# A change to a kernel

A Trainium2 kernel in raw Bass. Each change is traced through the code before it is run; then its result is given, and at the end why.

## The inputs

From the reference program:

~~~python
kernel_name = 'mk_seq_postln_d2_jaxref_r4_341c7e'
~~~

The reference program's inputs, by name, type and shape:

~~~text
L0_attn_x: float32 [4, 512, 512]
L0_attn_qk_w: float32 [512, 512]
L0_attn_vg_w: float32 [1024, 512]
L0_attn_o_w: float32 [512, 512]
L0_attn_a_w: float32 [16, 512]
L0_attn_b_w: float32 [16, 512]
L0_attn_b_bias: float32 [16]
L0_attn_beta_bias: float32 [16]
L0_attn_A_log: float32 [16]
L0_attn_dt_bias: float32 [16]
L0_attn_q_conv_w: float32 [256, 1, 4]
L0_attn_k_conv_w: float32 [256, 1, 4]
L0_attn_v_conv_w: float32 [512, 1, 4]
L0_ffn_gate_weight: float32 [8, 512]
L0_ffn_gate_up_weights: float32 [8, 704, 512]
L0_ffn_down_weights: float32 [8, 512, 352]
L0_ffn_shared_gate_up: float32 [1408, 512]
L0_ffn_shared_down: float32 [512, 704]
L1_attn_in_proj_w: float32 [2048, 512]
L1_attn_conv_w: float32 [1024, 4]
L1_attn_conv_b: float32 [1024]
L1_attn_x_proj_w: float32 [160, 1024]
L1_attn_dt_proj_w: float32 [1024, 128]
L1_attn_dt_proj_b: float32 [1024]
L1_attn_A_log: float32 [1024, 16]
L1_attn_D: float32 [1024]
L1_attn_out_proj_w: float32 [512, 1024]
L1_ffn_W_up: float32 [2048, 512]
L1_ffn_W_gate: float32 [2048, 512]
L1_ffn_W_down: float32 [512, 2048]
~~~

## The kernel

This version passes the check below. Parts that the changes do not touch are left out, as marked.

~~~python
from contextlib import ExitStack
import numpy as np
import concourse.bass as bass
from concourse import mybir
F32 = mybir.dt.float32
F32R = mybir.dt.float32r
U32 = mybir.dt.uint32
ALU = mybir.AluOpType
ACT = mybir.ActivationFunctionType
AX_X = mybir.AxisListType.X
ds = bass.ds
P = 128
B, T, D = 4, 512, 512
KT = D // P
# ... lines 15 to 26 left out
DI, NS, DTR = 1024, 16, 128
NDT = DI // P
# ... lines 29 to 42 left out
def build(nc, a, out):
    ctx = ExitStack()
    with ctx:
# ... lines 46 to 52 left out
        def rview(at, size, pat=None, **kw):
# ... lines 54 to 75 left out
        def view(at, size, pat=None, **kw):
# ... lines 77 to 117 left out
        c0 = [0]
# ... lines 119 to 134 left out
        mamd = const(NDT)
        malog = const(NDT * NS).rearrange("p (c n) -> p c n", c=NDT)
# ... lines 137 to 140 left out
        negA2 = sb("negA2", [P, NDT * NS])
# ... lines 142 to 144 left out
        psum = ctx.enter_context(nc.psum_tensor("psum", [P, 8, 512], F32))
# ... lines 146 to 150 left out
        names = """consts xload wload conv_mm first_ok conv_ok qs_ok vs_ok g_mm g_free g_out vt_out ab_mm gt_mm
        gt_a gt_d gt_row sq_ok nrm_mm std_ok rinv_ok bc_mm bc_used ab_used dch ach pch ini
        kx_ok g1_mm g_ev m_out m_in t_out t_in v_in pt_ok vb_ok
        kx2_ok qx_ok tx_ok ax_ok kt_mm kdx_ok ks_mm r_ok tr_mm vn_ok st_mm s_ok o_mm o_ok
        osq_ok ostd_ok on_ok o_out ol_in gl_in xl_in ot_mm on2 y_mm x_ok
# ... lines 156 to 162 stand in the diff
        s = {n: sem(n) for n in names}
        lnsq = tmpA[:]
        lnstd = dec[:, 0:2].rearrange("p a t -> p (a t)")
        lnrs = dec[:, 2:4].rearrange("p a t -> p (a t)")
        ot = view(17664, 2048, "p (t c) -> p t c", t=KT)
# ... lines 168 to 186 left out
        xpw = view(8192, NDT * (DTR + 2 * NS), "p (k m) -> p k m", k=NDT)
        dtw = view(9472, DI)
        cw = view(10496, 2048, "p (s w) -> p s w", s=2)
        xdt = view(12544, 512)
        bcs = view(13056, 512)
        xs = view(13568, 8192, "p (s c t) -> p s c t", s=2, c=NDT)
# ... lines 193 to 219 left out
        def ln_act(act, q):
            square_act(act, q)
            root_act(act, q)
        def square_act(act, q):
            act.wait_ge(s["ln_c"], q + 1)
            nc.scalar.activation(lnsq, x[:, :, (q % B) * T:(q % B + 1) * T], ACT.Square).then_inc(s["ln_sq"], 1)
        def root_act(act, q):
            act.wait_ge(s["ln_var"], q + 1)
            nc.scalar.activation(lnstd, psum[:, 7], ACT.Sqrt, bias=epsc[:, 1:2]).then_inc(s["ln_std"], 1)
        def ln_dve(dve, q):
            center_dve(dve, q)
            scale_dve(dve, q)
        def center_dve(dve, q):
            v = nc.vector
            xb = x[:, :, (q % B) * T:(q % B + 1) * T]
            dve.wait_ge(s["ln_mean"], q + 1)
            v.tensor_tensor(xb, xb, psum[:, 7].unsqueeze(1).broadcast_to([P, KT, T]), ALU.subtract).then_inc(s["ln_c"], 1)
        def scale_dve(dve, q):
            v = nc.vector
            xb = x[:, :, (q % B) * T:(q % B + 1) * T]
            dve.wait_ge(s["ln_std"], q + 1)
            v.reciprocal(lnrs, lnstd).then_inc(s["ln_c2"], 1)
            dve.wait_ge(s["ln_c2"], q + 1)
            v.tensor_tensor(xb, xb, lnrs.unsqueeze(1).broadcast_to([P, KT, T]), ALU.mult).then_inc(s["ln_done"], 1)
        def ln_pe(pe, q):
            mean_pe(pe, q)
            var_pe(pe, q)
        def mean_pe(pe, q):
            mm = nc.tensor.matmul
            pe.wait_ge(s["x_ok"], q + 1)
            xb = x[:, :, (q % B) * T:(q % B + 1) * T]
            for k in range(KT):
                ins = mm(psum[:, 7], onesd[:], xb[:, k], start=(k == 0), stop=(k == KT - 1))
            ins.then_inc(s["ln_mean"], 1)
        def var_pe(pe, q):
            mm = nc.tensor.matmul
            pe.wait_ge(s["ln_sq"], q + 1)
            for k in range(KT):
                ins = mm(psum[:, 7], onesd[:], lnsq[:, k], start=(k == 0), stop=(k == KT - 1))
            ins.then_inc(s["ln_var"], 1)
        block = ctx.enter_context(nc.Block())
        def moe_sync(sp):
# ... lines 262 to 265 left out
                        sp.wait_ge(s["f_gs"], n + 1)
                        sp.dma_start(gu[:, u], a["gu0"][ds(4 * g + u, 1)].rearrange("o p w -> p (o w)")).then_inc(s[f"f_gin{u}"], 16)
                        sp.wait_ge(s["f_ds"], n + 1)
                        sp.dma_start(dn[:, u], a["dn0"][ds(4 * g + u, 1)].rearrange("o p w -> p (o w)")).then_inc(s[f"f_din{u}"], 16)
# ... lines 270 to 281 stand in the diff
            sp.dma_start(dtw, a["dtw"]).then_inc(s["xw_in"], 16)
            def load(kind, b, i):
                n = slot_of(kind, b) + i
                sp.wait_ge(s["cw_used"], n + 1)
                src = a["inw"][:, i + 4 * (kind == "z")] if kind != "out" else a["outw"][:, i]
                sp.dma_start(cw[:, n % 2], src).then_inc(s[f"cw_in{n % 2}"], 16)
            def store_bc(b):
                sp.wait_ge(s["xd_ok"], 2 * b + 1)
                sp.dma_start(bc_scr[b], bcs[0:2 * NS]).then_inc(s["bc_out"], 16)
                sp.wait_ge(s["bc_out"], 16 * (b + 1))
            def fill_bc(f):
                if f >= 2:
                    sp.wait_ge(s["hc_ok"], 4 * (f - 1))
                for w in range(2):
                    n0 = w * NS + 2 * (f % 8)
                    sp.dma_start(BC[:, f % 2, w].rearrange("p n t -> p (n t)"),
                                 bc_scr[f // 16, n0:n0 + 2].rearrange("n t -> (n t)").partition_broadcast(P)
                                 ).then_inc(s[f"bc_in{f % 2}"], 16)
            for i in range(4):
                load("x", 0, i)
            store_bc(0)
# ... lines 303 to 317 stand in the diff
                    if ITS * b + it + 1 < ITS * B:
                        fill_bc(ITS * b + it + 1)
            for i in range(1, 4):
                load("z", B - 1, i)
            for i in range(4):
                load("out", B - 1, i)
# ... lines 324 to 333 left out
        def moe_pool(pool):
# ... lines 335 to 337 left out
            pool.sem_inc(s["f_m1"], 2)
            pool.sem_inc(s["f_act"], 2)
            with pool.Fori(0, B * NC0 // 2) as h:
                for u in range(2):
# ... lines 342 to 344 left out
                    nc.gpsimd.tensor_tensor(hm[:, u], hs[:, u], hu[:, u], ALU.mult).then_inc(s["f_m1"], 1)
# ... lines 346 to 348 left out
                    nc.gpsimd.tensor_tensor(ha[:, u], hm[:, u], hc[:, u], ALU.mult).then_inc(s["f_act"], 1)
        def scan_pool(pool):
            for b in range(B):
                for it in range(ITS):
                    h, f = it // 8, ITS * b + it
                    if it % 8 == 0:
                        pool.wait_ge(s["du_ok"], 2 * b + h + 1)
                    pool.wait_ge(s[f"bc_in{f % 2}"], 32 * (f // 2 + 1))
                    for q in range(4):
                        k, j = 4 * f + q, 4 * h + 2 * (q % 2)
                        pool.wait_ge(s["red_mm"], k + 1)
                        nc.gpsimd.tensor_tensor(dB[:, q], du[:, j:j + 2],
                                                BC[:, f % 2, 0, q // 2].unsqueeze(1).broadcast_to([P, 2, T]),
                                                ALU.mult).then_inc(s["db_ok"], 1)
        def ternary_pool(pool):
            pool.sem_inc(s["t_act"], 2)
            with pool.Fori(0, B * NC1 // 2) as h:
                for u in range(2):
# ... lines 367 to 370 left out
                    nc.gpsimd.tensor_tensor(ta[:, u], ts[:, u], tu[:, u], ALU.mult).then_inc(s["t_act"], 1)
        def route_act(act, b):
# ... lines 373 to 377 left out
            nc.scalar.copy(cbh[0:E, b], psum[0:E, 7]).then_inc(s["cb_ok"], 1)
        def moe_act(act):
            act.sem_inc(s["f_s"], 1)
            act.sem_inc(s["f_up"], 1)
            act.sem_inc(s["f_cb"], 1)
            def evac(n, u):
# ... lines 384 to 387 left out
                nc.scalar.copy(hu[:, u % 2], psum[:, 5]).then_inc(s["f_up"], 1)
                act.wait_ge(s["f_c"], n + 5)
                act.wait_ge(s["f_act"], n + 1)
                nc.scalar.copy(hc[:, u % 2], psum[:, 6]).then_inc(s["f_cb"], 1)
                act.wait_ge(s["f_act"], n + 3)
                act.wait_ge(s["f_du"], n + 3)
                nc.scalar.copy(hah[:, u % 2], ha[:, u % 2]).then_inc(s["f_hh"], 1)
            def round_x(b):
                if b >= 2:
                    act.wait_ge(s["y_mm"], B + b - 1)
                nc.scalar.copy(xh[:, b % 2], x[:, :, b * T:(b + 1) * T]).then_inc(s["xh_ok"], 1)
            act.wait_ge(s["ln_done"], B)
            round_x(0)
            for b in range(B):
                for u in range(4):
# ... lines 403 to 405 left out
                    if u == 2 and b:
                        ln_act(act, B + b - 1)
# ... lines 408 to 410 left out
            ln_act(act, 2 * B - 1)
        def scan_act(act):
            act.sem_inc(s["dt_ok"], 2)
# ... lines 414 to 417 left out
            def first_tap(b, c):
                act.wait_ge(s["c_mm"], NDT * b + c + 1)
                if b and c < 2:
                    act.wait_ge(s["sp_f"], 2 * b)
                if c >= 2:
                    act.wait_ge(s["c_sil"], NDT * b + c - 1)
                nc.scalar.activation(cacc[:, c % 2], psum[:, 4 + c % 2], ACT.Identity, scale=mamc[:, c, 3:4],
                                     bias=mamc[:, c, 4:5]).then_inc(s["c_first"], 1)
# ... lines 426 to 442 stand in the diff
                    act.wait_ge(s["sp_f"], 2 * b + h)
                ch.link(nc.scalar.activation(spe, dt[:, b % 2, 4 * h:4 * h + 4].rearrange("p c t -> p (c t)"), ACT.Abs))
                nc.scalar.activation(spe, spe, ACT.Exp, scale=-1.0).then_inc(s["sp_a"], 1)
            def log_half(b, h):
                act.wait_ge(s["sp_d"], 2 * b + h + 1)
                nc.scalar.activation(spu, spu, ACT.Ln).then_inc(s["sp_a"], 1)
            def decays(b, it, q):
                h, k = it // 8, 4 * (ITS * b + it) + q
                if it % 8 == 0 and q == 0:
                    act.wait_ge(s["sp_f"], 2 * b + h + 1)
                act.wait_ge(s["sc"], 2 * k + 2)
                n = 2 * (it % 8) + q // 2
                for i in range(2):
                    j = 4 * h + 2 * (q % 2) + i
                    ins = nc.scalar.activation(dA[:, q % 2, i], dt[:, b % 2, j], ACT.Exp, scale=negA2[:, j * NS + n:j * NS + n + 1])
                ins.then_inc(s["da_ok"], 1)
            def sums_out(b, h):
                act.wait_ge(s["red_mm"], 4 + 4 * (ITS * b + 8 * h + 8))
                for i in range(4):
                    nc.scalar.copy(dt[:, b % 2, 4 * h + i], psum[:, i]).then_inc(s["ys_ok"], 1)
            for c in range(NDT + 1):
                if c < NDT:
# ... lines 465 to 509 stand in the diff
            act.sem_inc(s["t_up"], 1)
            act.wait_ge(s["ln_done"], 3 * B)
            for w in range(2):
                act.wait_ge(s["tw_in"], 16)
# ... lines 514 to 524 left out
            def evac(n, u):
# ... lines 526 to 532 left out
                nc.scalar.copy(tah[u], ta[:, u % 2]).then_inc(s["th_ok"], 1)
            for b in range(B):
# ... lines 535 to 537 left out
                nc.scalar.copy(txh, x[:, :, b * T:(b + 1) * T]).then_inc(s["xh_ok"], 1)
# ... lines 539 to 548 left out
        def route_dve(dve, b, ch):
# ... lines 550 to 565 left out
            v.tensor_tensor(r_m1, r_m0, r_inv.unsqueeze(2).broadcast_to([P, 4, E]), ALU.mult).then_inc(s["rt_d"], 1)
# ... lines 567 to 570 left out
        def residual_only(dve, q):
            xb = x[:, :, (q % B) * T:(q % B + 1) * T]
            dve.wait_ge(s["y_mm"], q + 1)
            nc.vector.tensor_tensor(xb, xb, psum[:, 0:4], ALU.add).then_inc(s["x_ok"], 1)
# ... lines 575 to 623 left out
        def residual_dve(dve, q):
            xb = x[:, :, (q % B) * T:(q % B + 1) * T]
            dve.wait_ge(s["y_mm"], q + 1)
            nc.vector.tensor_tensor(xb, xb, psum[:, 0:4], ALU.add).then_inc(s["x_ok"], 1)
            dve.wait_ge(s["x_ok"], q + 1)
            ln_dve(dve, q)
        def scan_dve(dve):
            v = nc.vector
            ch = Chain(dve, s["dch2"])
            dve.sem_inc(s["c_ok"], 2)
            dve.sem_inc(s["sc"], 4)
            def conv(b, c):
                dve.wait_ge(s["c_first"], NDT * b + c + 1)
                o, ps = cacc[:, c % 2], psum[:, 4 + c % 2]
                for j in (1, 2, 3):
                    ins = v.scalar_tensor_tensor(out=o[:, j:], in0=ps[:, 0:T - j], scalar=mamc[:, c, 3 - j:4 - j],
                                                 in1=o[:, j:], op0=ALU.mult, op1=ALU.add)
                    if j < 3:
                        ch.link(ins)
                ins.then_inc(s["c_ok"], 1)
            def log1p_parts(b, h):
                dve.wait_ge(s["sp_a"], 4 * b + 2 * h + 1)
                ch.link(v.tensor_scalar(spu, spe, 1.0, None, ALU.add))
                v.scalar_tensor_tensor(out=spe, in0=spu, scalar=-1.0, in1=spe, op0=ALU.add, op1=ALU.subtract).then_inc(s["sp_d"], 1)
            def softplus(b, h):
                d = dt[:, b % 2, 4 * h:4 * h + 4].rearrange("p c t -> p (c t)")
                dve.wait_ge(s["sp_d"], 2 * b + h + 1)
                dve.wait_ge(s["sp_a"], 4 * b + 2 * h + 2)
                ch.link(v.tensor_tensor(spu, spu, spe, ALU.subtract))
                v.scalar_tensor_tensor(out=d, in0=d, scalar=0.0, in1=spu, op0=ALU.max, op1=ALU.add).then_inc(s["sp_f"], 1)
            def times_dt(b, h):
                dve.wait_ge(s["sp_f"], 2 * b + h + 1)
                dve.wait_ge(s["c_sil"], NDT * b + 4 * h + 4)
                v.tensor_tensor(du[:, 4 * h:4 * h + 4], dt[:, b % 2, 4 * h:4 * h + 4], xs[:, b % 2, 4 * h:4 * h + 4],
                                ALU.mult).then_inc(s["du_ok"], 1)
            def scan(b, it, q):
                k = 4 * (ITS * b + it) + q
                dve.wait_ge(s["da_ok"], k + 1)
                dve.wait_ge(s["db_ok"], k + 1)
                for i in range(2):
                    v.tensor_tensor_scan(dB[:, q, i], dA[:, q % 2, i], dB[:, q, i], 0.0, ALU.mult, ALU.add).then_inc(s["sc"], 1)
                if k:
                    times_c(k - 1)
            def times_c(k):
                f, q = k // 4, k % 4
                if q == 0:
                    dve.wait_ge(s[f"bc_in{f % 2}"], 32 * (f // 2 + 1))
                dve.wait_ge(s["sc"], 4 + 2 * k + 2)
# ... lines 672 to 688 stand in the diff
                log1p_parts(0, h)
                softplus(0, h)
# ... lines 691 to 735 stand in the diff
            v = nc.vector
            ch = Chain(dve, s["dch3"])
            dve.wait_ge(s["sum_mm"], 1)
            ch.link(v.tensor_reduce(tsc[:, 6:9], psum[:, 7, 0:6].rearrange("p (w h) -> p w h", h=2), AX_X, ALU.add))
            ch.link(v.tensor_scalar(tsc[:, 6:9], tsc[:, 6:9], D / (F1 * D), EPS_T, ALU.mult, ALU.add))
            ch.link(v.tensor_scalar(tsc[:, 9:12], tsc[:, 6:9], -1.0, None, ALU.mult))
            ch.link(v.tensor_scalar(tsc[:, 12:15], tsc[:, 6:9], 0.5, None, ALU.mult))
            ch.link(v.tensor_scalar(tsc[:, 6:9], tsc[:, 6:9], -0.5, None, ALU.mult))
            dve.sem_inc(s["sc_ok"], 1)
# ... lines 745 to 751 left out
            dve.sem_inc(s["tq_ok"], 1)
# ... lines 753 to 755 left out
            def residual(b):
                q = 3 * B + b
                xb = x[:, :, b * T:(b + 1) * T]
                dve.wait_ge(s["y_mm"], q + 1)
                v.scalar_tensor_tensor(out=xb, in0=psum[:, 0:4], scalar=tsc[:, 11:12], in1=xb, op0=ALU.mult,
                                       op1=ALU.add).then_inc(s["x_ok"], 1)
# ... lines 762 to 776 left out
            dve.wait_ge(s["x_ok"], 4 * B)
# ... lines 778 to 790 left out
        def moe_pe(pe):
            mm = nc.tensor.matmul
            R = lambda v: v
            for b in range(B):
# ... lines 795 to 824 left out
                for u in range(4):
# ... lines 826 to 829 left out
                    if u == 1:
                        pe.wait_ge(s["x_ok"], B + b)
# ... lines 832 to 841 left out
                pe.drain().then_inc(s["y_mm"], 1)
            ln_pe(pe, 2 * B - 1)
        def scan_pe(pe):
            mm = nc.tensor.matmul
            pe.wait_ge(s["xw_in"], 32)
            def proj(kind, b, c, bank, done):
                n = slot_of(kind, b) + c // 2
                pe.wait_ge(s[f"cw_in{n % 2}"], 16 * (n // 2 + 1))
                for k in range(KT):
                    at = ((c % 2) * KT + k) * P
                    ins = mm(psum[:, bank], cw[:, n % 2, at:at + P], x[:, k, b * T:(b + 1) * T], start=(k == 0), stop=(k == KT - 1))
                ins.then_inc(s[done], 1)
                if c % 2:
                    pe.wait_ge(s[done], NDT * b + c + 1)
                    pe.sem_inc(s["cw_used"], 1)
            def x_tile(b, c):
                if b:
                    if c < 2:
                        pe.wait_ge(s["dt_ok"], 2 + NDT * b)
                        if b >= 2:
                            pe.wait_ge(s["z_ok"], NDT * (b - 1))
                else:
                    pe.wait_ge(s["ln_done"], B + 1)
# ... lines 865 to 883 stand in the diff
            def sums(b, it, q):
                h, k = it // 8, 4 * (ITS * b + it) + q
                n = 2 * (it % 8) + q // 2
                if n == 0 and (b or h):
                    pe.wait_ge(s["ys_ok"], 4 * (2 * b + h))
                pe.wait_ge(s["hc_ok"], k + 1)
                for i in range(2):
                    ins = mm(psum[:, 2 * (q % 2) + i], ident, dB[:, q, i], start=(n == 0), stop=(n == NS - 1))
                ins.then_inc(s["red_mm"], 1)
            def z_tile(b, c):
                if c < 2:
                    pe.wait_ge(s["dt_ok"], 2 + NDT * min(b + 2, B))
                else:
# ... lines 897 to 966 stand in the diff
        def ternary_pe(pe):
            mm = nc.tensor.matmul
            pe.wait_ge(s["ab_ok"], 6)
            mm(psum[:, 7, 0:6], onesd[:], tsc[:, 0:6], start=True, stop=True).then_inc(s["sum_mm"], 1)
            pe.wait_ge(s["tq_ok"], 1)
            R = lambda v: v
            for b in range(B):
# ... lines 974 to 981 left out
                for c in range(NC1):
# ... lines 983 to 990 left out
                    if c == 2:
                        pe.wait_ge(s["x_ok"], 3 * B + b)
# ... lines 993 to 1000 left out
                pe.drain().then_inc(s["y_mm"], 1)
# ... lines 1002 to 1052 left out
        def _(pool):
# ... lines 1054 to 1060 left out
            def expand(dst, src, i, done):
                nc.gpsimd.tensor_tensor(dst.rearrange("p l (h j) -> p l h j", h=8),
                                        src[:, :, ds(i * CH, CH)].unsqueeze(2).broadcast_to([P, TL, 8, CH]),
                                        bmask.unsqueeze(1).unsqueeze(3).broadcast_to([P, TL, 8, CH]),
                                        ALU.mult).then_inc(done, 1)
# ... lines 1066 to 1084 left out
        def _(act):
            ch = Chain(act, s["ach"])
            act.wait_ge(s["ini"], 4)
            act.sem_inc(s["o_ok"], 1)
            act.wait_ge(s["consts"], 16)
            act.sem_inc(s["g_free"], 2)
# ... lines 1091 to 1137 left out
            with act.Fori(0, NCH // 2) as half:
                for u in range(2):
                    c = 2 * half
                    act.wait_ge(s["tr_mm"], c + u + 1)
                    nc.scalar.copy(Vn[:, u], psum[:, 1, 0:256].rearrange("p (l v) -> p l v", l=TL)).then_inc(s["vn_ok"], 1)
# ... lines 1143 to 1161 left out
        def _(dve):
# ... lines 1163 to 1165 left out
            dve.sem_inc(s["conv_ok"], 2)
            dve.sem_inc(s["f_gs"], 4)
            dve.sem_inc(s["f_ds"], 4)
            dve.sem_inc(s["f_hl"], 2)
            dve.sem_inc(s["tl_ok"], 2)
            dve.sem_inc(s["bc_used"], 4)
            dve.sem_inc(s["ab_used"], 2)
            dve.sem_inc(s["g_ev"], 2)
            dve.sem_inc(s["kdx_ok"], 1)
            for b in range(B):
# ... lines 1176 to 1189 left out
                v.tensor_scalar(uu, e, 1.0, None, ALU.add).then_inc(s["gt_d"], 1)
# ... lines 1191 to 1194 left out
                v.scalar_tensor_tensor(out=tmpA[0:H, 0], in0=tmpA[0:H, 0], scalar=0.0, in1=ln, op0=ALU.max,
                                       op1=ALU.add).then_inc(s["gt_d"], 1)
# ... lines 1197 to 1199 left out
                for i in range(4):
                    dve.wait_ge(s["bc_mm"], 4 * b + i + 1)
                    dst = KQ[:, 1 - i // 2, (i % 2) * B + b]
                    v.scalar_tensor_tensor(out=dst, in0=qks[:, i], scalar=SCALE if i < 2 else 1.0,
                                           in1=psum[:, (i + 1) % 2], op0=ALU.mult, op1=ALU.mult).then_inc(s["bc_used"], 1)
                dve.wait_ge(s["bc_used"], 4 + 4 * (b + 1))
                for hg in range(HG):
# ... lines 1207 to 1225 left out
                    v.tensor_tensor(LTB[:, l], LTB[:, l], pb, ALU.mult).then_inc(s["ab_used"], 1)
            dve.wait_ge(s["ab_used"], 2 + 2 * B)
            with dve.Fori(0, NCH // 2) as half:
                for u in range(2):
# ... lines 1230 to 1233 left out
                    v.tensor_tensor(AT[:, :, ds((c + u) * CH, CH)], g[:, :, CH:2 * CH], LT[:, :, ds((c + u) * CH, CH)],
                                    ALU.mult).then_inc(s["g_ev"], 1)
# ... lines 1236 to 1245 left out
            dve.sem_inc(s["pt_ok"], 1)
# ... lines 1247 to 1249 left out
            def expand(dst, src, i, done):
                v.tensor_tensor(dst.rearrange("p l (h j) -> p l h j", h=8),
                                src[:, :, ds(i * CH, CH)].unsqueeze(2).broadcast_to([P, TL, 8, CH]),
                                bmask.unsqueeze(1).unsqueeze(3).broadcast_to([P, TL, 8, CH]), ALU.mult).then_inc(done, 1)
            v.memset(S[:, 0], 0.0).then_inc(s["s_ok"], 1)
            with dve.Fori(0, NCH // 2) as half:
                for u in range(2):
# ... lines 1257 to 1263 left out
                    v.tensor_tensor(R[:, u], p1, nbg[:, :, ds(i, 1)].broadcast_to([P, TL, DV]), ALU.mult).then_inc(s["dvx"], 1)
                    dve.wait_ge(s["dvx"], 2 * i + 1)
                    v.tensor_tensor(R[:, u], R[:, u], V[:, :, ds(i, 1), :].rearrange("p l o v -> p l (o v)"), ALU.add).then_inc(s["r_ok"], 1)
                    dve.wait_ge(s["kt_mm"], i + 1)
                    v.tensor_tensor(KDX[:, u], psum[:, 4:6].rearrange("p s (l m) -> p (s l) m", m=P),
                                    dcol[:, :, ds(i, 1)].broadcast_to([P, TL, P]), ALU.mult).then_inc(s["kdx_ok"], 1)
                    dve.wait_ge(s["s_ok"], i + 1)
                    v.tensor_tensor(S1, S[:, u], gC[:, :, ds(i, 1)].broadcast_to([P, TL, DV]), ALU.mult).then_inc(s["dvx"], 1)
                    dve.wait_ge(s["dvx"], 2 * i + 2)
                    dve.wait_ge(s["st_mm"], i + 1)
                    v.tensor_tensor(S[:, 1 - u], S1, psum[:, 2, 0:256].rearrange("p (l v) -> p l v", l=TL),
                                    ALU.add).then_inc(s["s_ok"], 1)
            dve.wait_ge(s["osq_ok"], 1)
            dve.wait_ge(s["s_ok"], 1 + NCH)
            v.tensor_reduce(tmpA[:, 0, 0:256].rearrange("p (l c) -> p l c", l=TL), osq, AX_X, ALU.add).then_inc(s["ostd_ok"], 1)
            dve.wait_ge(s["ostd_ok"], 2)
            ch.link(v.reciprocal(tmpA[:, 2, 0:256], tmpA[:, 1, 0:256]))
            v.tensor_tensor(O, O, tmpA[:, 2, 0:256].rearrange("p (l c) -> p l c", l=TL).unsqueeze(3).broadcast_to([P, TL, NCH, DV]),
                            ALU.mult).then_inc(s["on_ok"], 1)
            dve.wait_ge(s["xl_in"], 32)
            for b in range(B):
                dve.wait_ge(s["ol_in"], 32 * (b + 1))
                for j in range(4):
                    dve.wait_ge(s["ot_mm"], 4 * b + j + 1)
                    v.tensor_tensor(on[:, j], psum[:, 4 + j % 2], gl[:, j], ALU.mult).then_inc(s["on2"], 1)
                xb = x[:, :, b * T:(b + 1) * T]
                dve.wait_ge(s["y_mm"], b + 1)
                v.tensor_tensor(xb, xb, psum[:, 0:4], ALU.add).then_inc(s["x_ok"], 1)
                dve.wait_ge(s["x_ok"], b + 1)
# ... lines 1293 to 1302 left out
        def _(pe):
# ... lines 1304 to 1306 left out
            pe.sem_inc(s["g1_mm"], 2)
            pe.sem_inc(s["o_mm"], 2)
            if STAGE >= 2:
                pe.sem_inc(s["f_c"], 4)
                pe.sem_inc(s["f_du"], 4)
                pe.sem_inc(s["cw_used"], 2)
                pe.sem_inc(s["red_mm"], 4)
                pe.sem_inc(s["t_dn"], 4)
            for b in range(B):
                pe.wait_ge(s["xload"], 64)
                xb = xin[:, :, b * T:(b + 1) * T]
# ... lines 1318 to 1394 left out
            for b in range(B):
# ... lines 1396 to 1404 left out
                if b:
                    pe.wait_ge(s["x_ok"], b)
# ... lines 1407 to 1409 left out
                ins.then_inc(s["y_mm"], 1)
# ... lines 1411 to 1421 left out
def kernel(**inp):
# ... lines 1423 to 1429 left out
    def lhs(w):
        return np.ascontiguousarray(w.T.reshape(w.shape[1] // P, P, w.shape[0]).transpose(1, 0, 2))
# ... lines 1432 to 1447 left out
    conv = np.concatenate([g["L0_attn_q_conv_w"], g["L0_attn_k_conv_w"], g["L0_attn_v_conv_w"]])[:, 0]
# ... lines 1449 to 1454 left out
    mamd = g["L1_attn_D"].reshape(NDT, P).T
    malog = g["L1_attn_A_log"].reshape(NDT, P, NS).transpose(1, 0, 2)
    cst = np.concatenate([flat(np.ascontiguousarray(v)) for v in (
        np.eye(P, dtype=f), selk, selkT, delta, smask, bmask, dl16, iota8, convw, hp,
# ... lines 1459 to 1469 left out
    gate = np.zeros((rows_all, D), f)
    up = np.zeros((rows_all, D), f)
    down = np.zeros((rows_all, D), f)
    gate[:E * FE] = gu_w[:, :FE].reshape(E * FE, D)
    up[:E * FE] = gu_w[:, FE:].reshape(E * FE, D)
    down[:E * FE] = g["L0_ffn_down_weights"].transpose(0, 2, 1).reshape(E * FE, D)
    gate[E * FE:E * FE + fs] = sh[:fs]
    up[E * FE:E * FE + fs] = sh[fs:]
    down[E * FE:E * FE + fs] = g["L0_ffn_shared_down"].T
    def gate_up(gt, upw, n):
        t = np.stack([gt.reshape(n, P, KT, P), upw.reshape(n, P, KT, P)])
        return t.transpose(1, 4, 3, 0, 2)
    gu0 = np.zeros((NC0, P, GUW), f)
    gu0[:, :, :2 * D] = gate_up(gate, up, NC0).reshape(NC0, P, 2 * D)
    own = np.minimum(np.arange(rows_all) // FE, E).reshape(NC0, P)
    for e in range(E + 1):
        gu0[:, e, 2 * D:] = own == e
    wu, wg, wd = g["L1_ffn_W_up"], g["L1_ffn_W_gate"], g["L1_ffn_W_down"]
    gu1 = np.stack([wu.reshape(NC1, P, KT, P), wg.reshape(NC1, P, KT, P)]).transpose(4, 1, 0, 3, 2).reshape(P, -1)
    dn1 = np.ascontiguousarray(wd.T).reshape(NC1, P, D).transpose(1, 0, 2).reshape(P, -1)
    arrays.update({
# ... lines 1491 to 1497 stand in the diff
        "dn1": dn1,
    })
    nc = bacc.Bacc("TRN2", target_bir_lowering=False, num_devices=1)
    arrays = {n: np.ascontiguousarray(v) for n, v in arrays.items()}
    aps = {n: nc.dram_tensor(f"in_{n}", v.shape, mybir.dt.from_np(v.dtype), kind="ExternalInput").ap()
           for n, v in arrays.items()}
    out = nc.dram_tensor("out_x", (P, KT, NTOK), F32, kind="ExternalOutput").ap()
# ... lines 1505 to 1507 left out
    return np.ascontiguousarray(y.transpose(2, 1, 0)).reshape(B, T, D)
~~~

## The check

Each version is built for the chip and then run in the instruction-level simulator with its race detector on. The run must end, and the outputs must be finite and agree with the reference within bounds. A version can fail by a data race, a semaphore race, a deadlock, NaN or inf, wrong values, a read of memory that it has not written, or a refusal by the build. The simulator fills memory that was never written with NaN and refuses most reads of bytes that still belong to an earlier tile. The race detector takes semaphore waits and drains, with what follows from them, as order. Queue order serves between TensorE's matmuls and transposes, except in the row-tile case below; on another engine it does not order a compute instruction's write after an earlier compute instruction's read, whatever the distance. It also counts as data races, when nothing orders them, two engines on one PSUM bank and 32-partition quadrant, reads included; two matmuls from different row tiles of one tiling mode into one bank and quadrant; and two Pool instructions in which different Q7 cores both read or both write the same 16 partitions, the cores being counted from each operand's start partition. A wait on an engine's compute instruction covers its earlier compute instructions. Most reads of SBUF or PSUM bytes last written under another tensor's name are refused, padding included.

## Change 1, to the kernel above

~~~diff
--- before.py
+++ after.py
@@ -156,7 +156,7 @@
         ln_mean ln_c ln_c2 ln_sq ln_var ln_std ln_done out_done dvx
         lg_mm rt_d rt_a rt_ok rt_mm cb_ok ci
         f_gu f_du f_g f_u f_c f_s f_up f_cb f_m1 f_act
-        xw_in cw_used c_mm c_first c_ok c_sil xp_mm xd_ok bc_out dt_mm dt_ok sp_a sp_d sp_f du_ok half_mm half_ok
+        xw_in cw_used c_mm c_first c_ok c_sil xp_mm xd_ok bc_out dt_mm dt_ok sp_a sp_d sp_f du_ok out_mm res_ok
         da_ok db_ok sc hc_ok red_mm ys_ok y_ok z_mm z_ok
         f_gh f_gs f_dh f_ds f_hh f_hl xh_ok xl_ok cl_ok tw_in tdw_in th_ok tl_ok ab_ok sum_mm sc_ok tq_ok t_g t_u t_s t_up t_act t_dn pool_steps ach2 dch2 dch3""".split()
         names += [f"f_gin{i}" for i in range(4)] + [f"f_din{i}" for i in range(4)] + ["cw_in0", "cw_in1"] + [f"bc_in{q}" for q in range(2)]
@@ -270,12 +270,14 @@
             if STAGE == 2:
                 sp.wait_ge(s["ln_done"], 2 * B)
                 sp.dma_start(out, x).then_inc(s["out_done"], 16)
+        OUT_BANK = (7, 4, 7, 6)
         ITS = 2 * NS // 2
         def slot_of(kind, b):
             if kind == "x":
-                return 12 * b - 8 if b else 0
-            z = 8 + 12 * b - 4 * (b == B - 1)
-            return z if kind == "z" else z + 4
+                return 12 * b - 12 if b >= 2 else 4 * b
+            if kind == "z":
+                return 8 + 12 * b - 4 * (b == B - 1)
+            return 16 + 12 * b - 4 * (b == B - 2) - 8 * (b == B - 1)
         def scan_sync(sp):
             sp.wait_ge(s["y_mm"], 2 * B)
             sp.dma_start(xpw, a["xpw"]).then_inc(s["xw_in"], 16)
@@ -303,15 +305,13 @@
             fill_bc(0)
             for b in range(B):
                 for it in range(ITS):
-                    if it == 7 and b + 1 < B:
-                        load("x", b + 1, 0)
-                    if it in (9, 10, 11) and b + 1 < B:
-                        load("x", b + 1, it - 8)
                     if b and it < 3:
                         load("z", b - 1, it + 1)
-                    if b and 3 <= it < 7:
-                        load("out", b - 1, it - 3)
-                    if it == 13 and b + 1 < B:
+                    if 3 <= it < 7 and b + 1 < B:
+                        load("x", b + 1, it - 3)
+                    if b and it in (7, 8, 10, 11):
+                        load("out", b - 1, it - 7 - (it >= 10))
+                    if it == 12 and b + 1 < B:
                         store_bc(b + 1)
                     if it == 15:
                         load("z", b, 0)
@@ -426,17 +426,21 @@
             def silu(b, c):
                 act.wait_ge(s["c_ok"], 2 + NDT * b + c + 1)
                 if b >= 2:
-                    act.wait_ge(s["y_mm"], 2 * B + b - 1)
+                    act.wait_ge(s["z_ok"], NDT * (b - 2) + c + 1)
                 nc.scalar.activation(xs[:, b % 2, c], cacc[:, c % 2], ACT.Silu).then_inc(s["c_sil"], 1)
-            def x_out(b):
-                act.wait_ge(s["xp_mm"], b + 1)
+            def bc_out(b):
+                act.wait_ge(s["xp_mm"], 2 * b + 1)
                 if b:
                     act.wait_ge(s["bc_out"], 16 * b)
-                nc.scalar.copy(bcs[0:2 * NS], psum[0:2 * NS, 7]).then_inc(s["xd_ok"], 1)
+                nc.scalar.copy(bcs[0:2 * NS], psum[0:2 * NS, 6]).then_inc(s["xd_ok"], 1)
+            def xdt_out(b):
+                act.wait_ge(s["xp_mm"], 2 * b + 2)
                 nc.scalar.copy(xdt, psum[:, 6]).then_inc(s["xd_ok"], 1)
             def dt_half(b, h):
                 for c in range(4 * h, 4 * h + 4):
                     act.wait_ge(s["dt_mm"], NDT * b + c + 1)
+                    if b >= 2 and c == 0:
+                        act.wait_ge(s["y_mm"], 2 * B + b - 1)
                     nc.scalar.activation(dt[:, b % 2, c], psum[:, 4 + c % 2], ACT.Identity, bias=dtb2[:, c:c + 1]).then_inc(s["dt_ok"], 1)
                 act.wait_ge(s["dt_ok"], 2 + NDT * b + 4 * h + 4)
                 if b or h:
@@ -465,45 +469,46 @@
                     first_tap(0, c)
                 if c:
                     silu(0, c - 1)
-            x_out(0)
+            bc_out(0)
+            xdt_out(0)
             for h in range(2):
                 dt_half(0, h)
                 log_half(0, h)
             for b in range(B):
-                q3, nx = 2 * B + b - 1, b + 1 if b + 1 < B else None
-                for it in range(ITS):
-                    decays(b, it, 0)
-                    decays(b, it, 1)
-                    if it == 0 and b:
-                        sums_out(b - 1, 1)
-                    if it == 8:
+                nx = b + 1 if b + 1 < B else None
+                for i in range(4 * ITS):
+                    decays(b, i // 4, i % 4)
+                    if b:
+                        if i == 1:
+                            dt_half(b, 1)
+                        if i == 2:
+                            sums_out(b - 1, 1)
+                        if i == 5:
+                            log_half(b, 1)
+                    if i == 34:
                         sums_out(b, 0)
-                    if it == 9 and b:
-                        root_act(act, q3)
+                    if b >= 2:
+                        if i == 23:
+                            square_act(act, 2 * B + b - 2)
+                        if i == 28:
+                            root_act(act, 2 * B + b - 2)
                     if nx:
-                        if it == 9:
-                            silu(nx, 0)
-                        if 10 <= it <= 13:
-                            silu(nx, 2 * it - 19)
-                        if 10 <= it <= 12:
-                            first_tap(nx, 2 * it - 18)
-                        if it >= 14:
-                            dt_half(nx, it - 14)
-                    decays(b, it, 2)
-                    if it == 8 and b:
-                        square_act(act, q3)
-                    if nx:
-                        if it in (8, 9):
-                            first_tap(nx, it - 8)
-                        if 10 <= it <= 12:
-                            silu(nx, 2 * it - 18)
-                            first_tap(nx, 2 * it - 17)
-                        if it == 13:
-                            x_out(nx)
-                        if it >= 14:
-                            log_half(nx, it - 14)
-                    decays(b, it, 3)
+                        c = (i - 22) // 2
+                        if i % 2 == 0 and 0 <= c < NDT:
+                            first_tap(nx, c)
+                        c = (i - 25) // 2
+                        if i % 2 and 0 <= c < NDT:
+                            silu(nx, c)
+                        if i == 47:
+                            bc_out(nx)
+                        if i == 51:
+                            xdt_out(nx)
+                        if i == 57:
+                            dt_half(nx, 0)
+                        if i == 62:
+                            log_half(nx, 0)
             sums_out(B - 1, 1)
+            ln_act(act, 3 * B - 2)
             ln_act(act, 3 * B - 1)
         def ternary_act(act):
             act.sem_inc(s["t_s"], 1)
@@ -672,17 +677,20 @@
                 v.tensor_tensor(dB[:, q], dB[:, q], BC[:, f % 2, 1, q // 2].unsqueeze(1).broadcast_to([P, 2, T]),
                                 ALU.mult).then_inc(s["hc_ok"], 1)
             def gate(b, c):
-                xc = xs[:, b % 2, c]
+                xc, yc = xs[:, b % 2, c], dt[:, b % 2, c]
                 dve.wait_ge(s["ys_ok"], NDT * b + c + 1)
-                v.scalar_tensor_tensor(out=xc, in0=xc, scalar=mamd[:, c:c + 1], in1=dt[:, b % 2, c], op0=ALU.mult,
+                v.scalar_tensor_tensor(out=yc, in0=xc, scalar=mamd[:, c:c + 1], in1=yc, op0=ALU.mult,
                                        op1=ALU.add).then_inc(s["y_ok"], 1)
                 dve.wait_ge(s["y_ok"], NDT * b + c + 1)
                 dve.wait_ge(s["z_mm"], NDT * b + c + 1)
-                v.tensor_tensor(xc, xc, psum[:, 4 + c % 2], ALU.mult).then_inc(s["z_ok"], 1)
-            def residual_half(b, m):
-                xb = x[:, 2 * m:2 * m + 2, b * T:(b + 1) * T]
-                dve.wait_ge(s["half_mm"], 2 * b + m + 1)
-                v.tensor_tensor(xb, xb, psum[:, 6:8], ALU.add).then_inc(s["half_ok" if m == 0 else "x_ok"], 1)
+                v.tensor_tensor(yc, yc, psum[:, 4 + c % 2], ALU.mult).then_inc(s["z_ok"], 1)
+            def residual_tile(b, m):
+                xb = x[:, m, b * T:(b + 1) * T]
+                if m < 3:
+                    dve.wait_ge(s["out_mm"], 3 * b + m + 1)
+                else:
+                    dve.wait_ge(s["y_mm"], 2 * B + b + 1)
+                v.tensor_tensor(xb, xb, psum[:, OUT_BANK[m]], ALU.add).then_inc(s["res_ok" if m < 3 else "x_ok"], 1)
             for c in range(NDT):
                 conv(0, c)
             for h in range(2):
@@ -691,45 +699,40 @@
             times_dt(0, 0)
             times_dt(0, 1)
             for b in range(B):
-                q3, nx = 2 * B + b - 1, b + 1 if b + 1 < B else None
-                for it in range(ITS):
-                    scan(b, it, 0)
-                    scan(b, it, 1)
+                nx = b + 1 if b + 1 < B else None
+                for i in range(4 * ITS):
+                    scan(b, i // 4, i % 4)
                     if b:
-                        if it == 0:
+                        if i == 2:
+                            log1p_parts(b, 1)
+                        if i == 6:
+                            softplus(b, 1)
+                        if i == 8:
                             times_dt(b, 1)
-                        if it < 4:
-                            gate(b - 1, 2 * it)
-                        if it == 8:
-                            center_dve(dve, q3)
-                        if it == 9:
-                            scale_dve(dve, q3)
+                        if i % 2 == 0 and 4 <= i < 4 + 2 * NDT:
+                            gate(b - 1, i // 2 - 2)
+                        if i in (38, 42, 53, 56):
+                            residual_tile(b - 1, (38, 42, 53, 56).index(i))
+                    if b >= 2:
+                        if i == 19:
+                            center_dve(dve, 2 * B + b - 2)
+                        if i == 28:
+                            scale_dve(dve, 2 * B + b - 2)
                     if nx:
-                        if 10 <= it <= 12:
-                            conv(nx, 2 * it - 18)
-                        if it >= 14:
-                            log1p_parts(nx, it - 14)
-                    scan(b, it, 2)
-                    scan(b, it, 3)
-                    if b:
-                        if it < 4:
-                            gate(b - 1, 2 * it + 1)
-                        if it in (5, 7):
-                            residual_half(b - 1, (it - 5) // 2)
-                    if nx:
-                        if it in (8, 9):
-                            conv(nx, it - 8)
-                        if 10 <= it <= 12:
-                            conv(nx, 2 * it - 17)
-                        if it >= 14:
-                            softplus(nx, it - 14)
-                        if it == 15:
+                        if i % 2 and 21 <= i < 21 + 2 * NDT:
+                            conv(nx, (i - 21) // 2)
+                        if i == 58:
+                            log1p_parts(nx, 0)
+                        if i == 61:
+                            softplus(nx, 0)
+                        if i == 63:
                             times_dt(nx, 0)
             times_c(4 * ITS * B - 1)
             for c in range(NDT):
                 gate(B - 1, c)
-            residual_half(B - 1, 0)
-            residual_half(B - 1, 1)
+            ln_dve(dve, 3 * B - 2)
+            for m in range(KT):
+                residual_tile(B - 1, m)
             dve.wait_ge(s["x_ok"], 3 * B)
             ln_dve(dve, 3 * B - 1)
         def ternary_dve(dve):
@@ -865,19 +868,29 @@
                 pe.wait_ge(s["c_ok"], NDT * b + c + 1)
                 pe.wait_ge(s["ln_done"], B + b + 1)
                 proj("x", b, c, 4 + c % 2, "c_mm")
-            def x_proj(b, k):
-                pe.wait_ge(s["c_sil"], NDT * b + k + 1)
-                if b and k == 0:
-                    pe.wait_ge(s["xd_ok"], 2 * b)
-                    if b >= 2:
-                        pe.wait_ge(s["ln_std"], 2 * B + b - 1)
-                mm(psum[0:2 * NS, 7], xpw[:, k, DTR:], xs[:, b % 2, k], start=(k == 0), stop=(k == NDT - 1))
-                ins = mm(psum[:, 6], xpw[:, k, 0:DTR], xs[:, b % 2, k], start=(k == 0), stop=(k == NDT - 1))
-                if k == NDT - 1:
+            def bc_part(b, h):
+                if h == 0:
+                    pe.wait_ge(s["c_sil"], NDT * (b + 1))
+                    if b:
+                        pe.wait_ge(s["xd_ok"], 2 * b)
+                    if b >= 3:
+                        pe.wait_ge(s["x_ok"], 2 * B + b - 2)
+                for k in range(4 * h, 4 * h + 4):
+                    ins = mm(psum[0:2 * NS, 6], xpw[:, k, DTR:], xs[:, b % 2, k], start=(k == 0), stop=(k == NDT - 1))
+                if h:
+                    ins.then_inc(s["xp_mm"], 1)
+            def xdt_part(b, h):
+                if h == 0:
+                    pe.wait_ge(s["xd_ok"], 2 * b + 1)
+                for k in range(4 * h, 4 * h + 4):
+                    ins = mm(psum[:, 6], xpw[:, k, 0:DTR], xs[:, b % 2, k], start=(k == 0), stop=(k == NDT - 1))
+                if h:
                     ins.then_inc(s["xp_mm"], 1)
             def dt_half(b, h):
                 pe.wait_ge(s["xd_ok"], 2 * b + 2)
                 pe.wait_ge(s["c_ok"], 2 + NDT * (b + 1))
+                if b >= 2:
+                    pe.wait_ge(s["res_ok"], 3 * (b - 2) + 2)
                 for c in range(4 * h, 4 * h + 4):
                     pe.wait_ge(s["dt_ok"], NDT * b + c + 1)
                     mm(psum[:, 4 + c % 2], dtw[:, c * P:(c + 1) * P], xdt, start=True, stop=True).then_inc(s["dt_mm"], 1)
@@ -897,70 +910,58 @@
                     pe.wait_ge(s["z_ok"], NDT * b + c - 1)
                 proj("z", b, c, 4 + c % 2, "z_mm")
             def output(b, m, h):
-                n = slot_of("out", b) + 2 * m + h
-                pe.wait_ge(s["z_ok"], NDT * b + 4 * h + 4)
-                pe.wait_ge(s[f"cw_in{n % 2}"], 16 * (n // 2 + 1))
+                n = slot_of("out", b) + m
                 if h == 0:
-                    if m:
-                        pe.wait_ge(s["half_ok"], b + 1)
-                    else:
-                        pe.wait_ge(s["xd_ok"], 2 * min(b + 2, B))
-                for k in range(4):
-                    for i in range(2):
-                        at = k * 2 * P + i * P
-                        ins = mm(psum[:, 6 + i], cw[:, n % 2, at:at + P], xs[:, b % 2, 4 * h + k],
-                                 start=(h + k == 0), stop=(h == 1 and k == 3))
-                ins.then_inc(s["cw_used"], 1)
+                    pe.wait_ge(s["z_ok"], NDT * (b + 1))
+                    pe.wait_ge(s[f"cw_in{n % 2}"], 16 * (n // 2 + 1))
+                    if m == 0 and b:
+                        pe.wait_ge(s["ln_std"], 2 * B + b)
+                    if m == 1 and b + 2 < B:
+                        pe.wait_ge(s["c_ok"], 2 + NDT * (b + 3))
+                    if m == 2:
+                        pe.wait_ge(s["res_ok"], 3 * b + 1)
+                    if m == 3:
+                        pe.wait_ge(s["xd_ok"], 2 * min(b + 3, B))
+                for k in range(4 * h, 4 * h + 4):
+                    ins = mm(psum[:, OUT_BANK[m]], cw[:, n % 2, k * P:(k + 1) * P], dt[:, b % 2, k],
+                             start=(k == 0), stop=(k == NDT - 1))
                 if h:
-                    pe.drain().then_inc(s["half_mm"], 1)
-                    if m:
-                        pe.wait_ge(s["half_mm"], 2 * b + 2)
-                        pe.sem_inc(s["y_mm"], 1)
+                    ins.then_inc(s["cw_used"], 1)
+                    pe.drain().then_inc(s["out_mm" if m < 3 else "y_mm"], 1)
             for c in range(NDT):
                 x_tile(0, c)
-                if c >= 2:
-                    x_proj(0, c - 2)
-            x_proj(0, 6)
-            x_proj(0, 7)
-            dt_half(0, 0)
-            dt_half(0, 1)
-            for b in range(B):
-                q3, nx = 2 * B + b - 1, b + 1 if b + 1 < B else None
-                for it in range(ITS):
+            for part in (bc_part, xdt_part, dt_half):
+                part(0, 0)
+                part(0, 1)
+            out_at = (32, 34, 36, 38, 48, 49, 50, 51)
+            for b in range(B):
+                nx = b + 1 if b + 1 < B else None
+                for i in range(4 * ITS):
+                    sums(b, i // 4, i % 4)
                     if b:
-                        if it < 4:
-                            z_tile(b - 1, 2 * it)
-                        if 4 <= it < 8:
-                            output(b - 1, (it - 4) // 2, it % 2)
-                        if it == 8:
-                            mean_pe(pe, q3)
-                        if it == 9:
-                            var_pe(pe, q3)
+                        if i % 2 == 0 and i < 2 * NDT:
+                            z_tile(b - 1, i // 2)
+                        if i in out_at:
+                            o = out_at.index(i)
+                            output(b - 1, o // 2, o % 2)
+                    if b >= 2:
+                        if i == 15:
+                            mean_pe(pe, 2 * B + b - 2)
+                        if i == 22:
+                            var_pe(pe, 2 * B + b - 2)
                     if nx:
-                        if 10 <= it <= 12:
-                            x_tile(nx, 2 * it - 18)
-                            x_proj(nx, 2 * it - 20)
-                        if it == 13:
-                            x_proj(nx, 6)
-                        if it >= 14:
-                            dt_half(nx, it - 14)
-                    sums(b, it, 0)
-                    sums(b, it, 1)
-                    if b and it < 4:
-                        z_tile(b - 1, 2 * it + 1)
-                    if nx:
-                        if it in (8, 9):
-                            x_tile(nx, it - 8)
-                        if 10 <= it <= 12:
-                            x_tile(nx, 2 * it - 17)
-                            x_proj(nx, 2 * it - 19)
-                        if it == 13:
-                            x_proj(nx, 7)
-                    sums(b, it, 2)
-                    sums(b, it, 3)
+                        if i % 2 == 0 and 16 <= i < 16 + 2 * NDT:
+                            x_tile(nx, i // 2 - 8)
+                        if i in (40, 42):
+                            bc_part(nx, (i - 40) // 2)
+                        if i in (44, 46):
+                            xdt_part(nx, (i - 44) // 2)
+                        if i in (53, 58):
+                            dt_half(nx, (i - 53) // 5)
             for c in range(NDT):
                 z_tile(B - 1, c)
-            for m in range(2):
+            ln_pe(pe, 3 * B - 2)
+            for m in range(KT):
                 for h in range(2):
                     output(B - 1, m, h)
             ln_pe(pe, 3 * B - 1)
@@ -1491,7 +1492,7 @@
         "gu0": gu0,
         "dn0": down.reshape(NC0, P, D),
         "inw": tiles(g["L1_attn_in_proj_w"]).reshape(P, 8, 1024),
-        "outw": lhs(g["L1_attn_out_proj_w"]).reshape(P, 2, 4, 2, 2 * P).transpose(0, 3, 1, 2, 4).reshape(P, 4, 1024),
+        "outw": lhs(g["L1_attn_out_proj_w"]).reshape(P, NDT, KT, P).transpose(0, 2, 1, 3).reshape(P, KT, 1024),
         "xpw": lhs(g["L1_attn_x_proj_w"]),
         "dtw": lhs(g["L1_attn_dt_proj_w"]).reshape(P, DI),
         "gu1": gu1,
~~~

### Trace

1. Hunks in order.
 - Names: `half_mm half_ok` become `out_mm res_ok`; the semaphore count is unchanged.
 - `OUT_BANK = (7, 4, 7, 6)` is new and `slot_of` is renumbered: `cw` slots and `cw_in0/1`, `cw_used`.
 - `scan_sync`: load order and `store_bc` move to `it == 12`.
 - `scan_act`: `silu` and `dt_half` waits change; `x_out` splits into `bc_out`/`xdt_out`, both on bank 6; the loop runs over i in 0..63, with `dt_half(b, 1)` at i = 1 of the next batch.
 - `scan_dve`: `gate` writes `dt` instead of `xs`; there are four residual tiles; the loop runs over i.
 - `scan_pe`: `bc_part`, `xdt_part`, `dt_half`, `output` per tile; the loop runs over i.
 - Host: `outw` has a new layout.

2. Weight slots. `slot_of` gives x0 0, x1 4, z0 8, x2 12, out0 16, z1 20, x3 24, out1 28, z2 32, out2 36, z3 40, out3 44. SP loads x1 in batch 0 at it 3-6, z0[0] at it 15, then z0[1..3], x2, out0 (it 7, 8, 10, 11 give index 0, 1, 2, 3), z1[0]. The last batch ends with z3 and out3. PE uses them in the same order (z at i 0-14, x at 16-30, output from 32). `load` waits `cw_used >= n + 1`, and `cw_used` starts at 2, so slot n waits for the use of n-2. The two sequences agree, and this closes.

3. Host layout. `lhs` gives (P, 8, 512); `.reshape(P, NDT, KT, P).transpose(0, 2, 1, 3)` gives (P, m, k, 128), and `output` reads `k * P` in slot m. The contraction runs over eight `dt` tiles. It agrees.

4. Bank 6 shared by bc and xdt. In batch 0 `bc_part` ends with `xp_mm` = 1, `bc_out` copies the bank and raises `xd_ok` to 1, and `xdt_part` waits `xd_ok >= 2 * b + 1`. Then `xdt_out` waits `xp_mm >= 2`. In batch 1 `bc_part` waits `xd_ok >= 2`. The accesses to the bank alternate under waits, and this closes. `store_bc(1)` waits `xd_ok >= 3`, met by the first copy of batch 1, which writes `bcs`.

5. The pipeline that paces the engines, with k = 64b + i. The counters are:
 - Pool k waits `red_mm >= k + 1`. `pe.sem_inc(s["red_mm"], 4)` starts it at 4, so Pool k needs sums 0..k-4. This fits the four `dB` slots and the `4 +` in `sums_out`.
 - `decays` k waits `sc >= 2k + 2`; `sc` starts at 4 and grows by 2 per scan, so it needs scans 0..k-2.
 - `scan` k waits `da_ok >= k + 1` and `db_ok >= k + 1`.
 
 If PE stops after sums(p), Pool, and with it DVE, can reach k = p + 4 - 1 + 1 - 1 = p + 3 at most. Direct check: sums 0..p give `red_mm` = p + 5, so k + 1 <= p + 5 and k <= p + 4. The first arithmetic was short by one; the bound is p + 4.

6. Convolution in batch 0, against that bound. `x_tile(1, c)` sits at PE i = 16 + 2c and waits `c_ok >= 8 + c + 1`, which is conv(1, c-2) at DVE i = 17 + 2c. That needs `first_tap(1, c-2)` at Act i = 18 + 2c, whose decays need scans up to 16 + 2c. PE stopped at 16 + 2c allows 20 + 2c. It closes. The last silu is at Act i = 39, and `bc_part(1, 0)` at PE i = 40 waits `c_sil >= 16`: open.

7. Half sums. PE i = 32 waits `ys_ok >= 4`; Act gives it at i = 34 after `red_mm >= 36`, which sums 0..31 provide. Act i = 34 needs scans up to 32; Pool may run to 35. It closes. `xdt_part` at PE 44 waits for `bc_out` at Act 47, which needs scans up to 45; the bound is 48. It closes.

8. `dt_half(1, 0)` on PE at i = 53. It waits `xd_ok >= 4` (Act 51, scans up to 49). Then tile c waits `dt_ok >= NDT*b + c + 1`: 9, 10, 11, 12. `dt_ok` is 2 + 8 = 10 after batch 0. Tile 2 needs 11, which is the evacuation of tile 0 in Act's `dt_half(nx, 0)` at i = 57. That needs scans up to 55; the bound is 53 + 4 = 57. It closes, and after Act i = 57 `dt_ok` is 14.

9. `dt_half(1, 1)` on PE at i = 58, from `(i - 53) // 5`. Its waits are 13, 14, 15, 16 for c = 4..7. Tiles 4 and 5 pass at 14. Tile 6 needs 15, which is the evacuation of tile 4 from bank 4. Where does Act do this? The loop has `dt_half(nx, 0)` at i = 57 only, and the second half is `if b: if i == 1: dt_half(b, 1)`, so in batch 1, after `decays(1, 0, 1)`.

 That `decays` has k = 65 and waits `sc >= 132`, which is 64 scans, 0..63. Scan 63 waits `db_ok >= 64`, so Pool must do k = 63, which waits `red_mm >= 64`: 60 sums, 0..59. PE has issued `sums` for i = 0..58 before the call at 58, which is 59 sums, and `red_mm` is 4 + 59 = 63. By the bound, k may reach 62 only.

 So PE waits for Act's tile 4, Act waits for scan 63, DVE waits for Pool's 63rd product, and Pool waits for sums(59), which stands behind PE's wait.

10. Can anything loosen the ring? `dt_ok` is raised by `act.sem_inc(s["dt_ok"], 2)` and by each evacuation; the PE wait formula and bank pairing fit the start value of 2. The initial 4 in `red_mm` is printed. Pool's queue is in index order, and the PE wait stands in the PE stream ahead of sums(59). The softplus at DVE 61 and `log_half` at Act 62 need scans up to 60 only, so execution does get as far as the ring. `fill_bc(16)` waits `hc_ok >= 60`, which does not change it. The suspicion is followed to a stop.

11. Later places, briefly. `z_tile(0, 0)` waits `dt_ok >= 18`, which Act i = 1 of batch 1 would give. `output` m = 3 waits `xd_ok >= 2 * min(b + 3, B)`; for b = 0 that is 6, given at Act 51, and PE's m = 3 stands at 50 and 51, after both `xdt_part` calls. `gate` writes `dt[:, b % 2]` and `dt_half` waits `y_mm >= 2 * B + b - 1` before reuse. `residual_tile` pairs each `OUT_BANK` with `out_mm` or `y_mm`. These code points lie after the stop.

12. Weighing. Nothing in steps 2-8 shows a fault before the end of batch 0: the shared bank 6, the slots and the half sums are each held by a printed wait. Step 9 is certain on every schedule, because it is a count short by one (63 against 64) in a cycle of in-order queues. The forecast is a hang in the first batch at PE i = 58, tile 6.

Verdict before the run: it deadlocks (chance of passing: 3 in 100).

### Result

The version deadlocked.

~~~text
DeadlockException: Deadlock detected!
simulate(): machine quiescent with 50 timeline(s) still parked — deadlock:
  core 0 I-10777: parked on SemWait { wait: SyncWait { sync_type: semaphore, id: 199, ant_name: Some("dt_ok"), wait_mode: sem_ge_imm, wait_value: Some(15), wait_reg: None }, receive_overhead_ns: 29 }
  core 0 I-2673: parked on SemWait { wait: SyncWait { sync_type: semaphore, id: 208, ant_name: Some("sc"), wait_mode: sem_ge_imm, wait_value: Some(132), wait_reg: None }, receive_overhead_ns: 8 }
[cut]
~~~

## Trying a fix

Step 9 found it: the parked `dt_ok` wait for 15 is tile 6 of PE's `dt_half(1, 1)`, and the `sc` wait for 132 is `decays(1, 0, 1)`, ahead of Act's evacuation. PE must issue sums(59) before that call; Act's place can stay. The message is cut.

~~~diff
--- before.py
+++ after.py
@@ -957,6 +957,6 @@
                         if i in (44, 46):
                             xdt_part(nx, (i - 44) // 2)
-                        if i in (53, 58):
-                            dt_half(nx, (i - 53) // 5)
+                        if i in (53, 60):
+                            dt_half(nx, (i - 53) // 7)
             for c in range(NDT):
                 z_tile(B - 1, c)
~~~

At i = 60 sums 0..60 are issued, so `red_mm` reaches 65 and Pool can make product 63. Scan 63 brings `sc` to 132, and Act evacuates tiles 4 and 5. The call still precedes sums(64) and `z_tile(0, 0)`, which needs `dt_ok` 18. The later waits, recounted for batches 1 to 3 and the tail, close. The risk is a race or value fault in code that had not run before, partly in left-out buffer placements. Chance of passing: 82 in 100.

The patched version passed the check.

The pass confirms that with PE's call at i = 60 the ring is gone and that the waits behind it close. The one run does not show that 60 is the least index; by the count 59 would do. The patched version was not run on a chip. The patch cures the fault, adds no wait and only moves PE's call for the second half two steps later, from i = 58 to i = 60.

"PE must issue sums(59) before that call" is too strong: with Act's place kept, only the waits of tiles 6 and 7 need it, and Act's call could have moved earlier instead.

## Why change 1 failed

Each engine runs its stream in order, so semaphore waits that form a cycle across streams never complete. That this cycle exists follows from the code's own waits and start values.

Before the change Act's `dt_half(nx, it - 14)` stood in the same batch: at `it` 15 it followed `decays` k = 61, which needs scan 59, while the 60 sums that PE had issued allowed Pool k = 63. The change moved both calls: PE's went ahead of sums(59), and Act's went behind `decays` k = 65, which needs scan 63. By the count, either move alone would not have closed this cycle.

A chip would hang too: the Trainium skill on debugging hangs names unsatisfiable semaphore waits as a cause.

The trace in hindsight. The forecast was right. Step 9 decided it, and its count for `red_mm` holds.

Step 9 is false in "DVE waits for Pool's 63rd product": index k = 63 is the 64th product, which `db_ok` >= 64 asks for.

Step 10 is false in "The softplus at DVE 61 and `log_half` at Act 62 need scans up to 60 only": softplus follows scan 61. The bound of 62 still lets it run.

Step 6 left `bc_part` open. It closes by count: the last silu, at Act i = 39, needs scan 37, and with PE stopped at i = 40 the bound is 44. The stop at tile 6 confirms that PE got past it.

Step 11 went briefly over the places behind the stop; the patched version ran through them and passed.

To carry over. When a producer's wait, or the evacuation that meets it, is moved in a software pipeline, count for each such wait how far the other engines can run with the producer stopped there, and check that the evacuation's place lies within that reach.
